# A change to a kernel

A Trainium2 kernel in raw Bass. Each change is traced through the code before it is run; then its result is given, and at the end why.

## The inputs

From the reference program:

~~~python
kernel_name = 'mk_conv_seq_d1_conv_nchw128_3d322e'
~~~

The reference program's inputs, by name, type and shape:

~~~text
x: float32 [32, 128, 56, 56]
L0_conv_w1: float32 [128, 128, 3, 3]
L0_conv_alpha1: float32 [1]
L0_conv_gamma1: float32 [128]
L0_conv_beta1: float32 [128]
L0_conv_w2: float32 [128, 128, 3, 3]
L0_conv_alpha2: float32 [1]
L0_conv_gamma2: float32 [128]
L0_conv_beta2: float32 [128]
~~~

## The kernel

This version passes the check below. Parts that the changes do not touch are left out, as marked.

~~~python
from contextlib import ExitStack
import concourse.bass as bass
import numpy as np
from concourse import mybir
F32 = mybir.dt.float32
F32R = mybir.dt.float32r
BF16 = mybir.dt.bfloat16
ALU = mybir.AluOpType
ACT = mybir.ActivationFunctionType
BN_EPS = 1e-5
Q_MIN, Q_MAX = -4.0, 3.0
ROUND = 12582912.0
SCALE = 24.0
SLOTS = 10
XBUFS = 7
ARENA_XBUFS = 6
KEPT = 4
HALVED = 2
def residual_block(nc, x, w1, alpha1, gamma1, beta1, w2, alpha2, gamma2, beta2, out):
    IMAGES, C, H, W = x.shape
    TAPS = w1.shape[2] * w1.shape[3]
    PIX = H * W
    GROUPS = 2
    G_TILES = 5
    TILES = GROUPS * G_TILES
    WINO = 4 * TILES
    N = TILES * W
    CHUNKS = [(40, 48), (48, 56)]
    NC = len(CHUNKS)
    PITCH = W + 1
    N_RUN = TILES * PITCH
    N_SIZE = (N_RUN + 7) // 8 * 8
    LEAD = 1
    M = 6
    PAIRS = M // 2
    QUAD = 4
    M_BANK = [[2, 4, 0, 6, 4, 2], [6, 4, 0, 2, 4, 6]]
    D_ROWS = H - WINO + 1
    D_PLANE = LEAD + D_ROWS * PITCH + 1
    P_PLANE = (LEAD + 2 * TILES * PITCH + 7) // 8 * 8
    D_SIZE = (D_PLANE + 7) // 8 * 8
    RELU_PARTS = [(WINO - 1, H), (0, WINO - 1)]
    NR = len(RELU_PARTS)
    SUMS = TAPS + 12
    WEIGHTS = TAPS + 15
    M_WEIGHT = [12, 15, 18, 21, 9, 6]
    NSQ = 3
    SUM_COLS = 4 + NC + 4
    COLS = SUM_COLS + NSQ
    SPILL = IMAGES - SLOTS
    STEPS = 2 * IMAGES
    AHEAD = 3
    PADS = 2 * (2 * PAIRS + 2) + 2
    LSQ_G = float(np.float32(1.0) / np.sqrt(np.float32(float(C * C * TAPS) * Q_MAX)))
# ... lines 55 to 57 left out
    y1_dram = nc.dram_tensor("conv1_spill", (SPILL, C, PIX), F32, kind="Internal").ap()
    y2_dram = nc.dram_tensor("conv2_spill", (SPILL, C, PIX), F32, kind="Internal").ap()
    with ExitStack() as ctx:
        def sb(name, shape, dt):
            return ctx.enter_context(nc.sbuf_tensor(name, shape, dt))
        def sem(name):
            return ctx.enter_context(nc.semaphore(name))
        slots = sb("slots", [C, SLOTS, W + PIX], F32)
        AT_W, AT_D = 0, PIX
        AT_QP = AT_D + 2 * D_SIZE + 2 * N_SIZE
        AT_V = AT_QP + 6 * N
        AT_P = AT_V + M * N
        TEMPS = AT_P + 2 * PAIRS * P_PLANE
        XBUF_AT = [AT_W, AT_QP + 6 * N - PIX, AT_V, AT_D, AT_P, TEMPS - PIX]
        size = TEMPS + 2 * N_SIZE
        assert WEIGHTS * C <= PIX and AT_D + PIX <= XBUF_AT[1] and 6 * N >= PIX
        assert AT_P + PIX <= AT_P + 3 * P_PLANE <= TEMPS - PIX
        base = (nc.sbuf_base + 31) // 32 * 32
        sb("plane_arena", [C, size], F32)
        def placed(name, n, dt, start):
            return nc.alloc_sbuf_tensor_at(name, [C, n], dt, offset=base + start * 4)
        w1T = nc.alloc_sbuf_tensor_at("w1T", [C, WEIGHTS, C], F32R, offset=base + AT_W * 4)
        w2_base = (nc.sbuf_base + 31) // 32 * 32
        sb("w2_arena", [C, PIX], F32)
        wT = [w1T, nc.alloc_sbuf_tensor_at("w2T", [C, WEIGHTS, C], F32R, offset=w2_base)]
        q_rows = placed("q_rows", 4 * N, F32, AT_QP)
        p_rows = placed("p_rows", 2 * N, F32, AT_QP + 4 * N)
        v_rows = placed("v_rows", M * N, F32, AT_V)
        v_plane = [[placed(f"v{k}_{part}", P_PLANE, F32R, AT_P + (2 * k + h) * P_PLANE) for k in range(PAIRS)]
                   for h, part in enumerate(("hi", "lo"))]
        d_plane = [placed(f"d_{part}", D_PLANE, F32R, AT_D + h * D_SIZE) for h, part in enumerate(("hi", "lo"))]
        m1, m3 = (placed(name, N_RUN, F32, AT_D + 2 * D_SIZE + k * N_SIZE) for k, name in enumerate(("m1", "m3")))
        d1, s1 = (placed(name, N_RUN, F32, TEMPS + k * N_SIZE) for k, name in enumerate(("d1", "s1")))
        xbuf = [placed(f"xbuf{b}", PIX, F32, XBUF_AT[b])[:, :] for b in range(ARENA_XBUFS)]
        xbuf.append(nc.alloc_sbuf_tensor_at("xbuf_w2", [C, PIX], F32, offset=w2_base)[:, :])
        ident = sb("ident", [C, C], BF16)
        alpha_in = sb("alpha_in", [C, 2], F32)
        gb = sb("gamma_beta", [C, 4], F32)
        alpha = sb("alpha_s", [C, 2], F32)
        alpha_squared = sb("alpha_squared", [C, 2], F32)
        tiny = sb("tiny", [C, 16], F32)
        minus_half = sb("minus_half", [C, 1], F32)
        affine = sb("affine", [C, 2, 2], F32)
        squares = sb("squares", [C, 2 * N], BF16)
        sums = [sb(f"sums{b}", [C, COLS], F32) for b in range(2)]
        totals = sb("totals", [C, 2, COLS], F32)
        minus_shift = sb("minus_shift", [C, 2], F32)
        psum = ctx.enter_context(nc.psum_tensor("conv_psum", [C, 8, 512], F32))
        w_raw = [slots[:, SLOTS - 1, W + k * C * TAPS:W + (k + 1) * C * TAPS] for k in range(2)]
        w_int = [slots[:, SLOTS - 2, W:W + C * SUMS // 2].bitcast(BF16),
                 nc.alloc_sbuf_tensor_at("w2_int", [C, SUMS * C], BF16,
                                         offset=w2_base + PIX * 4 - SUMS * C * 2)[:, :]]
        w_landed = [sem("w1_landed"), sem("w2_landed")]
        alpha_landed = sem("alpha_landed")
        small_landed = sem("small_landed")
        x0_top_landed = sem("x0_top_landed")
        x0_rest_landed = sem("x0_rest_landed")
        ident_zeroed = sem("ident_zeroed")
        ident_ready = sem("ident_ready")
        half_ready = sem("half_ready")
        pads_ready = sem("pads_ready")
        zeros_ready = sem("zeros_ready")
        dve_step = sem("dve_step")
        alpha_ready = sem("alpha_ready")
        w_int_ready = [sem("w1_int_ready"), sem("w2_int_ready")]
        transposed = sem("transposed")
        wT_ready = sem("wT_ready")
# ... lines 125 to 129 left out
        v_ready = sem("v_ready")
        hi_ready = [sem(f"hi{k}_ready") for k in range(PAIRS)]
        lo_ready = [sem(f"lo{k}_ready") for k in range(PAIRS)]
        direct_hi_ready = sem("direct_hi_ready")
        direct_lo_ready = sem("direct_lo_ready")
        relu_ready = sem("relu_ready")
        m_done = sem("m_done")
        outer_done = sem("outer_done")
        outer_rows_ready = sem("outer_rows_ready")
        m_copied = sem("m_copied")
        sums_ready = sem("sums_ready")
        rows_ready = sem("rows_ready")
        chunk_done = sem("chunk_done")
# ... lines 143 to 154 left out
        SR = 6
        RR = 4
        OR = 4
        OD = 2
        def slot(p, r0=0, r1=H):
            a, b = (r0 + 1) * W, (r1 + 1) * W
            if isinstance(p, int):
                return slots[:, p % SLOTS, a:b]
            return slots[:, bass.ds(p % SLOTS, 1), a:b].rearrange("c s n -> c (s n)")
        def every_fourth(p, r0):
            return slot(p, 0, WINO).rearrange("c (g r four w) -> c g r four w", g=GROUPS, four=4, w=W)[:, :, :, r0, :]
        def outer_two(p):
            rows = slot(p, 0, WINO).rearrange("c (r four w) -> c r four w", four=4, w=W)
            return rows[:, :, 0:4:3, :]
        def two_of_four(p, r0, first):
            rows = slot(p, r0, r0 + WINO).rearrange("c (r n) -> c r n", n=4 * W)
            return rows[:, :, first * W:(first + 2) * W]
        def dram_image(t, i):
            if isinstance(i, int):
                return t[i]
            return t[bass.ds(i, 1)].rearrange("b c n -> c (b n)")
        def rows_of(ap):
            return ap.rearrange("c (r w) -> c r w", w=W)
        def window(plane, r0, r1):
            at = LEAD + r0 * PITCH
            return plane[:, at:at + (r1 - r0) * PITCH].rearrange("c (r w) -> c r w", w=PITCH)[:, :, 0:W]
        def run_length(rows):
            return (rows * PITCH - 1 + 1) // 2 * 2
        def run(plane, r0, r1, shift):
            at = LEAD + r0 * PITCH + shift
            return plane[:, at:at + run_length(r1 - r0)]
        def bank_run(bank, rows):
            return psum[:, bank, 0:run_length(rows)]
        def bank_rows(bank, rows):
            at = bank * 512 - min(bank, 1)
            flat = psum.rearrange("c b n -> c (b n)")[:, at:at + rows * PITCH]
            col = min(bank, 1)
            return flat.rearrange("c (r w) -> c r w", w=PITCH)[:, :, col:col + W]
        def group_rows(bank):
            return psum[:, bank:bank + GROUPS, 0:G_TILES * PITCH].rearrange("c g (r w) -> c g r w", w=PITCH)[:, :, :, 0:W]
        G_RUN = run_length(G_TILES)
        def group_runs(bank):
            return psum[:, bank:bank + GROUPS, 0:G_RUN]
        def chunk_bank(b, j):
            return M_BANK[1 - b][0] + j
        def grouped(ap):
            return ap.rearrange("c (g n) -> c g n", g=GROUPS)[:, :, 0:G_RUN]
        def rows_in_group(ap, grp):
            return ap[:, grp * G_TILES * PITCH:(grp + 1) * G_TILES * PITCH].rearrange(
                "c (r w) -> c r w", w=PITCH)[:, :, 0:W]
        def pair_window(half, k):
            return window(v_plane[half][k], 0, 2 * TILES)
        def pair_rows(k):
            return rows_of(v_rows[:, 2 * k * N:2 * (k + 1) * N])
        W_LOTS = [[(0, 8), (8, 9), (9, 17), (17, SUMS)], [(0, 8), (8, 16), (16, SUMS)]]
        W_BANK = [[0, 1, 4, 5], [2, 3, 0]]
        EXPLICIT = 10
        TAKES = 6
        def w_bank(k, h):
            return psum[:, W_BANK[k][h], :].bitcast(BF16)
        def clip_taps(k):
            return nc.vector.tensor_scalar(w_raw[k], w_raw[k], tiny[:, 2 + k:3 + k], Q_MAX, ALU.mult, ALU.min)
        def round_taps(k):
            return nc.vector.tensor_scalar(w_raw[k], w_raw[k], Q_MIN, ROUND, ALU.max, ALU.add)
        def integer_taps(k):
            return nc.vector.tensor_scalar(w_int[k][:, 0:TAPS * C].rearrange("o (t c) -> o c t", t=TAPS),
                                           w_raw[k].rearrange("o (c t) -> o c t", t=TAPS),
                                           ROUND, None, ALU.subtract)
        SUM_OPS = 6
        def sum_taps(k, n):
            g0, g1, g2 = (w_int[k][:, kh * 3 * C:(kh + 1) * 3 * C] for kh in range(3))
            a, b, c, d = (w_int[k][:, (TAPS + 3 * j) * C:(TAPS + 3 * j + 3) * C] for j in range(4))
            out, in0, scalar, in1 = ((b, g2, 1.0, g0), (d, g2, 4.0, g0), (a, g1, 1.0, b), (b, g1, -1.0, b),
                                     (c, g1, 2.0, d), (d, g1, -2.0, d))[n]
            return nc.vector.scalar_tensor_tensor(out=out, in0=in0, scalar=scalar, in1=in1, op0=ALU.mult, op1=ALU.add)
        TURN = SLOTS - KEPT
        FINAL = ([(2 * SPILL + q, (2 * SPILL + q) % IMAGES, None) for q in range(TURN)]
                 + [(2 * SPILL + k % TURN, (SPILL + k) % IMAGES, k) for k in range(SPILL)]
                 + [(2 * SPILL + q, (2 * SPILL + q) % IMAGES, None) for q in range(TURN, SLOTS)])
        def parts_of(j):
            return [(0, H)] if j < IMAGES - HALVED else [(0, H // 2), (H // 2, H)]
        PARTS_BEFORE = [sum(len(parts_of(i)) for i in range(j)) for j in range(IMAGES + 1)]
        def stored(j):
            return out_stored[j % XBUFS], 16 * sum(len(parts_of(i)) for i in range(j % XBUFS, j + 1, XBUFS))
        block = ctx.enter_context(nc.Block())
        @block.sync
        def _(sp):
            def squared_through(g):
                sp.wait_ge(squared, g * NSQ + (NSQ + 1))
            for k, a in enumerate((alpha1, alpha2)):
                sp.dma_start(alpha_in[:, k:k + 1], a.rearrange("(a n) -> a n", a=1).to_broadcast([C, 1])
                             ).then_inc(alpha_landed, 16)
            sp.dma_start(w_raw[0], w1.rearrange("o c a b -> o (c a b)")).then_inc(w_landed[0], 16)
            top = (WINO - 1) * W
            sp.dma_start(slot(0, WINO - 1, H), xi[0, :, top:PIX]).then_inc(x0_rest_landed, 16)
            sp.dma_start(slot(0, 0, WINO - 1), xi[0, :, 0:top]).then_inc(x0_top_landed, 16)
            sp.dma_start(slot(1), xi[1]).then_inc(x_landed[1], 16)
            sp.dma_start(w_raw[1], w2.rearrange("o c a b -> o (c a b)")).then_inc(w_landed[1], 16)
            sp.dma_start(slot(2), xi[2]).then_inc(x_landed[0], 16)
            def phase1_load(m, b, old=None, lot=None):
                sp.wait_ge(qp_ready, (m - 2) * 2 + 2)
                if isinstance(m, int) and m == SLOTS - 2:
                    sp.wait_ge(wT_ready, TAKES)
                if isinstance(m, int) and m == SLOTS - 1:
                    sp.wait_ge(w_int_ready[1], 1)
                if old is not None:
                    squared_through(old)
                    sp.wait_ge(y1_stored[b], lot * 16 + 16)
                sp.dma_start(slot(m), dram_image(xi, m)).then_inc(x_landed[b], 16)
            def phase1_store(k, b, lot):
                squared_through(k)
                if not (isinstance(lot, int) and lot == 0):
                    sp.wait_ge(y1_stored[b], lot * 16)
                sp.dma_start(dram_image(y1_dram, k), slot(k)).then_inc(y1_stored[b], 16)
            FIRST = SLOTS - AHEAD
            for k in range(FIRST):
# ... lines 271 to 280 left out
            for b in range(2):
                sp.wait_ge(y1_stored[b], 16 * (SPILL // 2))
            def phase2_load(m, b, old, lot):
                sp.wait_ge(relu_ready, (m - 2) * NR + NR)
                squared_through(old + IMAGES)
                sp.wait_ge(y2_stored[b], lot * 16 + 16)
                sp.dma_start(slot(m + SPILL), dram_image(y1_dram, old)).then_inc(y1_landed[b], 16)
            def phase2_store(k, b, lot):
                squared_through(k + IMAGES)
                if not (isinstance(lot, int) and lot == 0):
                    sp.wait_ge(y2_stored[b], lot * 16)
                sp.dma_start(dram_image(y2_dram, k), slot(k + SPILL)).then_inc(y2_stored[b], 16)
            for k in range(FIRST):
                phase2_store(k, k % 2, k // 2)
# ... lines 295 to 302 left out
            def load_residual(j):
                sp.dma_start(xbuf[j % XBUFS], xi[FINAL[j][1]]).then_inc(res_landed[j % XBUFS], 16)
            def load_y2(j):
                sp.wait_ge(*stored(j - TURN))
                sp.dma_start(slot(FINAL[j][0]), y2_dram[FINAL[j][2]]).then_inc(y2_landed[j % XBUFS], 16)
            sp.wait_ge(m_done, IMAGES * QUAD + 1)
            load_residual(0)
            sp.wait_ge(v_ready, STEPS * PAIRS)
            load_residual(1)
            for k in range(PAIRS):
                sp.wait_ge(lo_ready[k], STEPS)
            load_residual(2)
            sp.wait_ge(chunk_done, STEPS * NC)
            sp.wait_ge(sums_ready, STEPS * SR - 2)
            load_residual(3)
            sp.wait_ge(m_done, STEPS * QUAD)
            load_residual(4)
            for b in range(2):
                sp.wait_ge(y2_stored[b], 16 * (SPILL // 2))
            sp.wait_ge(outer_done, STEPS * OD)
            load_residual(5)
            load_residual(6)
# ... lines 325 to 329 left out
                    load_y2(j + TURN)
            for j in range(IMAGES - XBUFS, IMAGES):
                sp.wait_ge(*stored(j))
        @block.gpsimd
        def _(pool):
            nc.gpsimd.memset(minus_half[:, :], -0.5).then_inc(half_ready, 1)
            nc.gpsimd.memset(ident[:, :], 0.0).then_inc(ident_zeroed, 1)
            pool.wait_ge(ident_zeroed, 1)
            nc.gpsimd.affine_select(out=ident[:, :], in_=ident[:, :], compare_op=ALU.not_equal, fill=1.0, base=0,
                                    pattern=[[-1, C]], channel_multiplier=1).then_inc(ident_ready, 1)
            for plane in (*v_plane[0], *v_plane[1], *d_plane):
                nc.gpsimd.memset(plane[:, 0:LEAD].bitcast(F32), 0.0).then_inc(pads_ready, 1)
                rows = (plane.shape[1] - LEAD) // PITCH
                nc.gpsimd.memset(plane[:, LEAD:LEAD + rows * PITCH].rearrange("c (r w) -> c r w", w=PITCH)
                                 [:, :, W:PITCH].bitcast(F32), 0.0).then_inc(pads_ready, 1)
            for plane in d_plane:
                nc.gpsimd.memset(plane[:, D_PLANE - 1:D_PLANE].bitcast(F32), 0.0).then_inc(pads_ready, 1)
            def lo_of_pair(g, k):
                pool.wait_ge(hi_ready[k], g + 1)
                nc.gpsimd.tensor_tensor(pair_window(1, k), pair_rows(k), pair_window(0, k).bitcast(F32),
                                        ALU.subtract).then_inc(lo_ready[k], 1)
            pool.wait_ge(half_ready, 1)
            for k in range(2):
                lo_of_pair(k * IMAGES, 0)
                lo_of_pair(k * IMAGES, 1)
                with pool.Fori(k * IMAGES, (k + 1) * IMAGES - 1) as g:
                    pool.wait_ge(direct_lo_ready, g + 2)
                    lo_of_pair(g, 2)
                    lo_of_pair(g + 1, 0)
                    lo_of_pair(g + 1, 1)
                lo_of_pair((k + 1) * IMAGES - 1, 2)
                pool.wait_ge(var_ready, k + 1)
                nc.gpsimd.tensor_tensor(tiny[:, 1:2], tiny[:, 0:1], minus_half[:, :], ALU.pow).then_inc(powed, 1)
        @block.scalar
        def _(act):
            for k, v in enumerate((gamma1, beta1, gamma2, beta2)):
                act.dma_start(gb[:, k:k + 1], v.rearrange("(c n) -> c n", n=1)).then_inc(small_landed, 16)
            def take(k, h, first, end, plane, scale):
                n = end - first
                nc.scalar.activation(wT[k][:, first:end, :],
                                     w_bank(k, h)[:, plane * C:(plane + n) * C].rearrange("c (t o) -> c t o", o=C),
                                     ACT.Copy, scale=scale).then_inc(wT_ready, 1)
            def take_w1():
                act.wait_ge(transposed, 1)
                take(0, 0, 0, 8, 0, SCALE)
                act.wait_ge(transposed, 2)
                take(0, 1, 8, 9, 0, SCALE)
                take(0, 0, 9, 12, 0, SCALE / 4)
                act.wait_ge(transposed, 3)
                take(0, 2, 12, 18, 0, -SCALE / 6)
                take(0, 2, 18, 20, 6, SCALE / 24)
                act.wait_ge(transposed, 4)
                take(0, 3, 20, 24, 0, SCALE / 24)
# ... lines 383 to 393 left out
            def hi_pair(g, k):
                act.wait_ge(v_ready, g * PAIRS + (k + 1))
                if not (isinstance(g, int) and g == 0):
                    if k < 2:
                        act.wait_ge(m_done, g * QUAD + (2 * k + 2 - QUAD))
                    else:
                        act.wait_ge(outer_done, g * OD)
                nc.scalar.copy(pair_window(0, k), pair_rows(k)).then_inc(hi_ready[k], 1)
            def hi_direct(g, p):
                if not (isinstance(g, int) and g == 0):
                    act.wait_ge(chunk_done, g * NC)
                nc.scalar.copy(window(d_plane[0], 0, D_ROWS),
                               rows_of(slot(p + SLOTS, WINO - 1))).then_inc(direct_hi_ready, 1)
            def take_m(g, b, j):
                if not (isinstance(g, int) and g == 0):
                    act.wait_ge(sums_ready, g * SR + (2 * j + 2 - SR))
                act.wait_ge(m_done, g * QUAD + (2 * j + 1))
                nc.scalar.copy(grouped((m1, m3)[j][:, :]), group_runs(M_BANK[b][2 * j])).then_inc(m_copied, 1)
            def take_chunk(g, p, b, j):
                r0, r1 = CHUNKS[j]
                col = 4 + j
                act.wait_ge(chunk_done, g * NC + (j + 1))
                nc.scalar.activation(rows_of(slot(p + SLOTS, r0, r1)), bank_rows(chunk_bank(b, j), r1 - r0), ACT.Identity,
                                     accum_out=sums[b][:, col:col + 1]).then_inc(evac_done, 1)
            def square(g, p, b, phase, part, last=False):
                order = g * NSQ + (-1, 1, 2 if last else 3)[part]
                if part == 0 and isinstance(g, int) and g % IMAGES == 0:
                    order = g * NSQ
                if not (isinstance(order, int) and order == 0):
                    act.wait_ge(squared, order)
                if part == 0:
                    act.wait_ge(evac_done, g * NC + NC)
                    y, n = slot(p + 2 * SLOTS, WINO, H), (H - WINO) * W
                    into = squares[:, 0:n]
                elif part == 1:
                    act.wait_ge(rows_ready, g * RR + RR)
                    y, n = two_of_four(p + SLOTS, 0, 1), 2 * N
                    into = squares[:, 0:n].rearrange("c (r n) -> c r n", n=2 * W)
                else:
                    act.wait_ge(outer_rows_ready, g * OR + OR)
                    y, n = outer_two(p + SLOTS), 2 * N
                    into = squares[:, 0:n].rearrange("c (r two w) -> c r two w", two=2, w=W)
                col = SUM_COLS + part
                nc.scalar.activation(into, y, ACT.Square,
                                     bias=minus_shift[:, phase:phase + 1],
                                     accum_out=sums[b][:, col:col + 1]).then_inc(squared, 1)
            def relu(m, part):
                y = slot(m + SPILL, *RELU_PARTS[part])
                nc.scalar.activation(y, y, ACT.Relu, bias=affine[:, 0, 1:2],
                                     scale=affine[:, 0, 0:1]).then_inc(relu_ready, 1)
            def step(g, p, b, phase, first=False, last=False, input_ready=None, relu_next=None):
                take_m(g, b, 0)
                hi_pair(g, 2)
                if not last:
                    hi_pair(g + 1, 0)
                take_m(g, b, 1)
                if not first:
                    square(g - 1, p + (SLOTS - 1), 1 - b, phase, 2)
                if not last:
                    hi_pair(g + 1, 1)
                if relu_next is not None:
                    relu_next()
                if not last:
                    if not first:
                        act.wait_ge(totalled, g)
                    take_chunk(g + 1, p + 1, 1 - b, 0)
                square(g, p, b, phase, 1)
                if not last:
                    take_chunk(g + 1, p + 1, 1 - b, 1)
                    if input_ready is not None:
                        input_ready()
                        hi_direct(g + 2, p + 2)
                    square(g + 1, p + 1, 1 - b, phase, 0)
                if last:
                    square(g, p, b, phase, 2, last=True)
            def phase1(n, b, lot, **kind):
                def x_ready():
                    act.wait_ge(x_landed[b], lot * 16 + 16)
                step(n, n, b, 0, input_ready=x_ready, **kind)
            act.wait_ge(x0_rest_landed, 16)
            hi_direct(0, 0)
            take_w1()
            hi_pair(0, 0)
            hi_pair(0, 1)
            for j in range(NC):
                take_chunk(0, 0, 0, j)
            act.wait_ge(x_landed[1], 16)
            hi_direct(1, 1)
            act.wait_ge(shift_ready, 1)
            square(0, 0, 0, 0, 0)
            phase1(0, 0, 0, first=True)
            phase1(1, 1, 1)
            with act.Fori(1, (IMAGES - 2) // 2) as i:
                for b in range(2):
                    phase1(i * 2 + b, b, i + b)
            step(IMAGES - 2, IMAGES - 2, 0, 0)
            step(IMAGES - 1, IMAGES - 1, 1, 0, last=True)
            for h in range(3):
                take_w2(h)
            def phase2(m, b, first=False, last=False, landed=None, more=True):
                def relu_next():
                    if landed is not None:
                        act.wait_ge(y1_landed[b], landed * 16)
                    for part in range(NR):
                        relu(m + 2, part)
                def relu_over():
                    act.wait_ge(relu_ready, m * NR + 3 * NR)
                step(m + IMAGES, m + SPILL, b, 1, first, last, relu_over if more else None,
                     relu_next if more else None)
            act.wait_ge(affine_ready, 1)
            relu(0, 0)
            act.wait_ge(relu_ready, 1)
            hi_direct(IMAGES, SPILL)
            relu(0, 1)
            hi_pair(IMAGES, 0)
            relu(1, 0)
            hi_pair(IMAGES, 1)
            relu(1, 1)
            for j in range(NC):
                take_chunk(IMAGES, SPILL, 0, j)
            act.wait_ge(relu_ready, 2 * NR)
            hi_direct(IMAGES + 1, SPILL + 1)
            act.wait_ge(shift_ready, 2)
# ... lines 517 to 528 left out
            for j, (p, image, _) in enumerate(FINAL):
                for n, (r0, r1) in enumerate(parts_of(j)):
                    count = PARTS_BEFORE[j] + n + 1
                    act.wait_ge(added, count)
                    z = slot(p, r0, r1)
                    nc.scalar.activation(z, z, ACT.Relu, bias=affine[:, 1, 1:2]).then_inc(final_ready, 1)
                    act.wait_ge(final_ready, count)
                    if j >= XBUFS and n == 0:
                        act.wait_ge(*stored(j - XBUFS))
                    act.dma_start(oi[image][:, r0 * W:r1 * W], z).then_inc(out_stored[j % XBUFS], 16)
        @block.vector
        def _(dve):
            steps = [0]
            def link(ins):
                steps[0] += 1
                ins.then_inc(dve_step, 1)
                dve.wait_ge(dve_step, steps[0])
# ... lines 546 to 555 left out
            def stt(out, in0, scalar, in1):
                return nc.vector.scalar_tensor_tensor(out=out, in0=in0, scalar=scalar, in1=in1,
                                                      op0=ALU.mult, op1=ALU.add)
            def at_least(semaphore, count):
                if not (isinstance(count, int) and count == 0):
                    dve.wait_ge(semaphore, count)
            def q_of(j, n=1):
                return q_rows[:, :].rearrange("c (i f) -> c i f", f=4 * W)[:, :, j * W:(j + n) * W]
            def p_of(j):
                return p_rows[:, :].rearrange("c (i f) -> c i f", f=2 * W)[:, :, j * W:(j + 1) * W]
            def make_front(g, p, between=None):
                v = [rows_of(v_rows[:, k * N:(k + 1) * N]) for k in range(M)]
                at_least(v_ready, g * PAIRS)
                stt(q_rows[:, :], slot(p, -1, WINO - 1), -4.0, slot(p, 1, WINO + 1)).then_inc(qp_ready, 1)
                def first_pair():
                    dve.wait_ge(qp_ready, g * 2 + 1)
                    at_least(lo_ready[0], g)
                    nc.vector.tensor_tensor(v[0], q_of(2), q_of(1), ALU.add)
                    nc.vector.tensor_tensor(v[1], q_of(2), q_of(1), ALU.subtract).then_inc(v_ready, 1)
                def make_p():
                    nc.vector.tensor_tensor(p_rows[:, :].rearrange("c (i f) -> c i f", f=2 * W), two_of_four(p, 0, 2),
                                            two_of_four(p, 0, 0), ALU.subtract).then_inc(qp_ready, 1)
                if between is None:
                    first_pair()
                    make_p()
                else:
                    make_p()
                    first_pair()
                    between()
                dve.wait_ge(qp_ready, g * 2 + 2)
                at_least(lo_ready[1], g)
                stt(v[2], p_of(0), 2.0, p_of(1))
                stt(v[3], p_of(0), -2.0, p_of(1)).then_inc(v_ready, 1)
            def make_outer(g):
                at_least(lo_ready[2], g)
                both = v_rows[:, 4 * N:6 * N].rearrange("c (two r w) -> c r two w", two=2, w=W)
                q4 = q_rows[:, :].rearrange("c (i four w) -> c i four w", four=4, w=W)
                nc.vector.tensor_tensor(both, q4[:, :, 2:4, :], q4[:, :, 0:2, :], ALU.subtract).then_inc(v_ready, 1)
            def lo_direct(g, p):
                dve.wait_ge(direct_hi_ready, g + 1)
                nc.vector.tensor_tensor(window(d_plane[1], 0, D_ROWS), rows_of(slot(p, WINO - 1)),
                                        window(d_plane[0], 0, D_ROWS).bitcast(F32),
                                        ALU.subtract).then_inc(direct_lo_ready, 1)
            m2, m3_banks, m4 = ([group_runs(M_BANK[b][k]) for b in range(2)] for k in (1, 2, 3))
            d, s = grouped(d1[:, :]), grouped(s1[:, :])
            def first_difference(g, b):
                at_least(outer_rows_ready, g * OR - 2 if not (isinstance(g, int) and g == 0) else 0)
                dve.wait_ge(m_copied, g * 2 + 1)
                dve.wait_ge(m_done, g * QUAD + 2)
                nc.vector.tensor_tensor(s, grouped(m1[:, :]), m2[b], ALU.add).then_inc(sums_ready, 1)
                at_least(outer_rows_ready, g * OR)
                nc.vector.tensor_tensor(d, grouped(m1[:, :]), m2[b], ALU.subtract).then_inc(sums_ready, 1)
            def second_difference(g, b):
                dve.wait_ge(m_copied, g * 2 + 2)
                dve.wait_ge(m_done, g * QUAD + 4)
                nc.vector.tensor_tensor(m3_banks[b], grouped(m3[:, :]), m4[b], ALU.subtract).then_inc(sums_ready, 1)
                dve.wait_ge(sums_ready, g * SR + 3)
                nc.vector.tensor_tensor(m4[b], grouped(m3[:, :]), m4[b], ALU.add).then_inc(sums_ready, 1)
            def row(g, p, b, r, bank, scalar, in1, ready):
                for grp in range(GROUPS):
                    col = r + grp * (4 + NC)
                    in0 = psum[:, bank + grp, 0:G_TILES * PITCH].rearrange("c (r w) -> c r w", w=PITCH)[:, :, 0:W]
                    nc.vector.scalar_tensor_tensor(out=every_fourth(p, r)[:, grp, :, :], in0=in0, scalar=scalar,
                                                   in1=rows_in_group(in1, grp), op0=ALU.mult, op1=ALU.add,
                                                   accum_out=sums[b][:, col:col + 1]).then_inc(ready, 1)
            def inner_rows(g, p, b):
                row(g, p, b, 1, M_BANK[b][2], 2.0, d1, rows_ready)
                dve.wait_ge(sums_ready, g * SR + 4)
                row(g, p, b, 2, M_BANK[b][3], 4.0, s1, rows_ready)
                dve.wait_ge(rows_ready, g * RR + GROUPS)
                stt(d, m3_banks[b], 8.0, d).then_inc(sums_ready, 1)
                dve.wait_ge(rows_ready, g * RR + RR)
                stt(s, m4[b], 1.0, s).then_inc(sums_ready, 1)
            def outer_row(g, p, b, j):
                dve.wait_ge(outer_done, g * OD + (j + 1))
                dve.wait_ge(sums_ready, g * SR + SR)
                row(g, p, b, (0, 3)[j], M_BANK[b][QUAD + j], 1.0, (s1, d1)[j], outer_rows_ready)
            def add_totals(g, b, phase, last=False):
                dve.wait_ge(squared, g * NSQ + (NSQ if last else NSQ + 1))
                at_least(totalled, g)
                nc.vector.tensor_tensor(totals[:, phase, :], totals[:, phase, :], sums[b][:, :],
                                        ALU.add).then_inc(totalled, 1)
            def find_shift(g, phase):
                dve.wait_ge(evac_done, g * NC + NC)
                link(nc.vector.reduce_sum(tiny[:, 13:14], sums[0][:, 4:4 + NC], mybir.AxisListType.X))
                nc.vector.tensor_scalar(minus_shift[:, phase:phase + 1], tiny[:, 13:14], -1.0 / ((H - WINO) * W), None,
                                        ALU.mult).then_inc(shift_ready, 1)
            def step(g, p, b, phase, first=False, last=False, input_ready=None, extra=None):
                first_difference(g, b)
                second_difference(g, b)
                inner_rows(g, p, b)
                if not last:
                    make_outer(g + 1)
                if not first and not last:
                    add_totals(g - 1, 1 - b, phase)
                if extra is not None:
                    extra()
                if input_ready is not None:
                    input_ready()
                    make_front(g + 2, p + 2, lambda: outer_row(g, p, b, 0))
                    lo_direct(g + 2, p + 2)
                else:
                    outer_row(g, p, b, 0)
                outer_row(g, p, b, 1)
                if last:
                    add_totals(g - 1, 1 - b, phase)
            def batchnorm_affine(phase):
# ... lines 663 to 674 left out
                link(nc.vector.tensor_scalar(t, var, 0.0, alpha_squared[:, phase:phase + 1], ALU.max, ALU.mult))
                nc.vector.tensor_scalar(v, t, BN_EPS, None, ALU.add).then_inc(var_ready, 1)
                link(nc.vector.tensor_scalar(minus_mean, total, -1.0 / n, None, ALU.mult))
                dve.wait_ge(small_landed, 4 * 16)
# ... lines 679 to 684 left out
                nc.vector.tensor_scalar(affine[:, phase, 1:2], minus_mean, affine[:, phase, 0:1], be,
                                        ALU.mult, ALU.add).then_inc(affine_ready, 1)
            def phase1(n, b, lot, first=False, extra=None):
                def x_ready():
                    dve.wait_ge(x_landed[b], lot * 16 + 16)
                step(n, n, b, 0, first, input_ready=x_ready, extra=extra)
            def clip_w2():
                dve.wait_ge(w_landed[1], 16)
                link(clip_taps(1))
            def round_w2():
                link(round_taps(1))
            def integer_w2():
                integer_taps(1).then_inc(w_int_ready[1], 1)
            def sum_w2(n):
                def one():
                    if n == 0:
                        dve.wait_ge(w_int_ready[1], 1)
                    if n < SUM_OPS - 1:
                        link(sum_taps(1, n))
                    else:
                        sum_taps(1, n).then_inc(w_int_ready[1], 1)
                return one
            dve.wait_ge(w_landed[0], 16)
            link(clip_taps(0))
            link(round_taps(0))
            integer_taps(0).then_inc(w_int_ready[0], 1)
            lo_direct(0, 0)
            dve.wait_ge(w_int_ready[0], 1)
            for n in range(SUM_OPS - 1):
                link(sum_taps(0, n))
            sum_taps(0, SUM_OPS - 1).then_inc(w_int_ready[0], 1)
            dve.wait_ge(zeros_ready, 2)
            dve.wait_ge(x0_top_landed, 16)
# ... lines 718 to 720 left out
            make_front(1, 1)
            find_shift(0, 0)
            lo_direct(1, 1)
            phase1(0, 0, 0, first=True)
            phase1(1, 1, 1, extra=clip_w2)
            phase1(2, 0, 1, extra=round_w2)
            phase1(3, 1, 2, extra=integer_w2)
            for n in range(4, EXPLICIT):
                phase1(n, n % 2, n // 2 + n % 2, extra=sum_w2(n - 4))
            with dve.Fori(EXPLICIT // 2, (IMAGES - 2) // 2) as i:
                for b in range(2):
                    phase1(i * 2 + b, b, i + b)
            step(IMAGES - 2, IMAGES - 2, 0, 0)
            step(IMAGES - 1, IMAGES - 1, 1, 0, last=True)
            add_totals(IMAGES - 1, 1, 0, last=True)
            batchnorm_affine(0)
            def phase2(m, b, first=False):
                def relu_over():
                    dve.wait_ge(relu_ready, m * NR + 3 * NR)
                step(m + IMAGES, m + SPILL, b, 1, first, input_ready=relu_over)
            lo_direct(IMAGES, SPILL)
            dve.wait_ge(relu_ready, NR)
            make_front(IMAGES, SPILL)
            make_outer(IMAGES)
            dve.wait_ge(relu_ready, 2 * NR)
            make_front(IMAGES + 1, SPILL + 1)
            find_shift(IMAGES, 1)
# ... lines 748 to 771 left out
        def _(pe):
            def transpose_lot(k, h):
                first, end = W_LOTS[k][h]
                for t in range(first, end):
                    last = nc.tensor.transpose(w_bank(k, h)[:, (t - first) * C:(t - first + 1) * C],
                                               w_int[k][:, t * C:(t + 1) * C], ident[:, :])
                last.then_inc(transposed, 1)
            def product(g, b, w, k):
                for grp in range(GROUPS):
                    for kw in range(3):
                        for half in range(2):
                            r0 = (k % 2) * TILES + grp * G_TILES
                            last = nc.tensor.matmul(bank_run(M_BANK[b][k] + grp, G_TILES),
                                                    w[:, M_WEIGHT[k] + kw, :],
                                                    run(v_plane[half][k // 2], r0, r0 + G_TILES, kw - 1),
                                                    start=(kw == 0 and half == 0),
                                                    stop=(kw == 2 and half == 1))
                return last
            def inner_products(g, b, w):
                first_step = isinstance(g, int) and g == 0
                for k in range(QUAD):
                    if k == 0:
                        pe.wait_ge(lo_ready[0], g + 1)
                    if k == 2:
                        pe.wait_ge(lo_ready[1], g + 1)
                    if k == 3:
                        pe.wait_ge(evac_done, g * NC + NC)
                    if not first_step:
                        if k == 0:
                            pe.wait_ge(sums_ready, g * SR)
                        if k == 1:
                            pe.wait_ge(outer_rows_ready, g * OR - 2)
                        if k == 3:
                            pe.wait_ge(outer_rows_ready, g * OR)
                    product(g, b, w, k).then_inc(m_done, 1)
            def outer_products(g, b, w, last=False):
                pe.wait_ge(lo_ready[2], g + 1)
                pe.wait_ge(sums_ready, g * SR + 2)
                product(g, b, w, QUAD).then_inc(outer_done, 1)
                if last:
                    pe.wait_ge(m_copied, g * 2 + 1)
                else:
                    pe.wait_ge(evac_done, g * NC + 2 * NC)
                product(g, b, w, QUAD + 1).then_inc(outer_done, 1)
            taps = sorted(((kh, kw) for kh in range(3) for kw in range(3)), key=lambda t: t != (1, 1))
            def chunk(g, b, j, w):
                if j == 0:
                    pe.wait_ge(direct_lo_ready, g + 1)
                    if not (isinstance(g, int) and g % IMAGES == 0):
                        pe.wait_ge(m_copied, g * 2 - 1)
                for n, (kh, kw) in enumerate(taps):
                    r0 = CHUNKS[j][0] + kh - 1
                    r1 = min(H, CHUNKS[j][1] + kh - 1)
                    for half in range(2):
                        last = nc.tensor.matmul(bank_run(chunk_bank(b, j), r1 - r0),
                                                w[:, kh * 3 + kw, :],
                                                run(d_plane[half], r0 - WINO + 1, r1 - WINO + 1, kw - 1),
                                                start=(n == 0 and half == 0), stop=(n == TAPS - 1 and half == 1))
                last.then_inc(chunk_done, 1)
            def chunks(g, b, w):
                for j in range(NC):
                    chunk(g, b, j, w)
            def convolve(g, b, w):
                inner_products(g, b, w)
                chunks(g + 1, 1 - b, w)
                outer_products(g, b, w)
            pe.wait_ge(ident_ready, 1)
            pe.wait_ge(w_int_ready[0], 1)
            transpose_lot(0, 0)
            transpose_lot(0, 1)
            pe.wait_ge(wT_ready, 2)
            pe.wait_ge(pads_ready, PADS)
            chunk(0, 0, 0, wT[0])
            pe.wait_ge(w_int_ready[0], 2)
            transpose_lot(0, 2)
            transpose_lot(0, 3)
            chunk(0, 0, 1, wT[0])
            pe.wait_ge(wT_ready, TAKES)
            convolve(0, 0, wT[0])
            convolve(1, 1, wT[0])
# ... lines 852 to 856 left out
            outer_products(IMAGES - 1, 1, wT[0], last=True)
            pe.wait_ge(w_int_ready[1], 2)
            pe.wait_ge(sums_ready, IMAGES * SR)
            for h in range(3):
                transpose_lot(1, h)
            pe.wait_ge(wT_ready, 2 * TAKES)
            chunks(IMAGES, 0, wT[1])
            with pe.Fori(IMAGES // 2, IMAGES - 1) as i:
# ... lines 865 to 869 left out
_INS = ["x", "L0_conv_w1", "L0_conv_alpha1", "L0_conv_gamma1", "L0_conv_beta1",
        "L0_conv_w2", "L0_conv_alpha2", "L0_conv_gamma2", "L0_conv_beta2"]
def kernel(**inputs):
# ... lines 873 to 876 left out
    for name in _INS:
        a = np.ascontiguousarray(inputs[name])
        arrays[f"in_{name}"] = a
        args.append(nc.dram_tensor(f"in_{name}", a.shape, mybir.dt.from_np(a.dtype), kind="ExternalInput").ap())
    o = nc.dram_tensor("out", arrays["in_x"].shape, F32, kind="ExternalOutput").ap()
# ... lines 882 to 885 left out
~~~

## The check

Each version is built for the chip and then run in the instruction-level simulator with its race detector on. The run must end, and the outputs must be finite and agree with the reference within bounds. A version can fail by a data race, a semaphore race, a deadlock, NaN or inf, wrong values, a read of memory that it has not written, or a refusal by the build. The simulator fills memory that was never written with NaN and refuses most reads of bytes that still belong to an earlier tile.

## Change 1, to the kernel above

~~~diff
--- before.py
+++ after.py
@@ -41,6 +41,7 @@
     D_SIZE = (D_PLANE + 7) // 8 * 8
     RELU_PARTS = [(WINO - 1, H), (0, WINO - 1)]
     NR = len(RELU_PARTS)
+    SPLIT = CHUNKS[0][1] + 1
     SUMS = TAPS + 12
     WEIGHTS = TAPS + 15
     M_WEIGHT = [12, 15, 18, 21, 9, 6]
@@ -63,14 +64,15 @@
         def sem(name):
             return ctx.enter_context(nc.semaphore(name))
         slots = sb("slots", [C, SLOTS, W + PIX], F32)
-        AT_W, AT_D = 0, PIX
-        AT_QP = AT_D + 2 * D_SIZE + 2 * N_SIZE
+        AT_W, AT_QP = 0, PIX
         AT_V = AT_QP + 6 * N
-        AT_P = AT_V + M * N
+        AT_D = AT_V + 4 * N
+        AT_V2 = AT_D + 2 * D_SIZE + 2 * N_SIZE
+        AT_P = AT_V2 + 2 * N
         TEMPS = AT_P + 2 * PAIRS * P_PLANE
-        XBUF_AT = [AT_W, AT_QP + 6 * N - PIX, AT_V, AT_D, AT_P, TEMPS - PIX]
+        XBUF_AT = [AT_W, AT_QP, AT_V, AT_P - PIX, AT_P, TEMPS - PIX]
         size = TEMPS + 2 * N_SIZE
-        assert WEIGHTS * C <= PIX and AT_D + PIX <= XBUF_AT[1] and 6 * N >= PIX
+        assert WEIGHTS * C <= PIX <= 6 * N and AT_V + PIX <= AT_P - PIX
         assert AT_P + PIX <= AT_P + 3 * P_PLANE <= TEMPS - PIX
         base = (nc.sbuf_base + 31) // 32 * 32
         sb("plane_arena", [C, size], F32)
@@ -82,7 +84,7 @@
         wT = [w1T, nc.alloc_sbuf_tensor_at("w2T", [C, WEIGHTS, C], F32R, offset=w2_base)]
         q_rows = placed("q_rows", 4 * N, F32, AT_QP)
         p_rows = placed("p_rows", 2 * N, F32, AT_QP + 4 * N)
-        v_rows = placed("v_rows", M * N, F32, AT_V)
+        v_rows = [placed("v_inner_rows", 4 * N, F32, AT_V), placed("v_outer_rows", 2 * N, F32, AT_V2)]
         v_plane = [[placed(f"v{k}_{part}", P_PLANE, F32R, AT_P + (2 * k + h) * P_PLANE) for k in range(PAIRS)]
                    for h, part in enumerate(("hi", "lo"))]
         d_plane = [placed(f"d_{part}", D_PLANE, F32R, AT_D + h * D_SIZE) for h, part in enumerate(("hi", "lo"))]
@@ -97,6 +99,7 @@
         alpha_squared = sb("alpha_squared", [C, 2], F32)
         tiny = sb("tiny", [C, 16], F32)
         minus_half = sb("minus_half", [C, 1], F32)
+        minus_round = sb("minus_round", [C, 1], F32)
         affine = sb("affine", [C, 2, 2], F32)
         squares = sb("squares", [C, 2 * N], BF16)
         sums = [sb(f"sums{b}", [C, COLS], F32) for b in range(2)]
@@ -115,6 +118,8 @@
         ident_zeroed = sem("ident_zeroed")
         ident_ready = sem("ident_ready")
         half_ready = sem("half_ready")
+        minus_round_ready = sem("minus_round_ready")
+        w_rounded = [sem("w1_rounded"), sem("w2_rounded")]
         pads_ready = sem("pads_ready")
         zeros_ready = sem("zeros_ready")
         dve_step = sem("dve_step")
@@ -133,6 +138,9 @@
         direct_hi_ready = sem("direct_hi_ready")
         direct_lo_ready = sem("direct_lo_ready")
         relu_ready = sem("relu_ready")
+        first_relu_ready = sem("first_relu_ready")
+        first_hi_ready = sem("first_hi_ready")
+        first_lo_ready = sem("first_lo_ready")
         m_done = sem("m_done")
         outer_done = sem("outer_done")
         outer_rows_ready = sem("outer_rows_ready")
@@ -205,7 +213,9 @@
         def pair_window(half, k):
             return window(v_plane[half][k], 0, 2 * TILES)
         def pair_rows(k):
-            return rows_of(v_rows[:, 2 * k * N:2 * (k + 1) * N])
+            if k == 2:
+                return rows_of(v_rows[1][:, :])
+            return rows_of(v_rows[0][:, 2 * k * N:2 * (k + 1) * N])
         W_LOTS = [[(0, 8), (8, 9), (9, 17), (17, SUMS)], [(0, 8), (8, 16), (16, SUMS)]]
         W_BANK = [[0, 1, 4, 5], [2, 3, 0]]
         EXPLICIT = 10
@@ -217,9 +227,9 @@
         def round_taps(k):
             return nc.vector.tensor_scalar(w_raw[k], w_raw[k], Q_MIN, ROUND, ALU.max, ALU.add)
         def integer_taps(k):
-            return nc.vector.tensor_scalar(w_int[k][:, 0:TAPS * C].rearrange("o (t c) -> o c t", t=TAPS),
-                                           w_raw[k].rearrange("o (c t) -> o c t", t=TAPS),
-                                           ROUND, None, ALU.subtract)
+            return nc.scalar.activation(w_int[k][:, 0:TAPS * C].rearrange("o (t c) -> o c t", t=TAPS),
+                                        w_raw[k].rearrange("o (c t) -> o c t", t=TAPS),
+                                        ACT.Identity, bias=minus_round[:, :])
         SUM_OPS = 6
         def sum_taps(k, n):
             g0, g1, g2 = (w_int[k][:, kh * 3 * C:(kh + 1) * 3 * C] for kh in range(3))
@@ -309,10 +319,11 @@
             load_residual(0)
             sp.wait_ge(v_ready, STEPS * PAIRS)
             load_residual(1)
-            for k in range(PAIRS):
+            for k in range(2):
                 sp.wait_ge(lo_ready[k], STEPS)
+            sp.wait_ge(chunk_done, STEPS * NC)
             load_residual(2)
-            sp.wait_ge(chunk_done, STEPS * NC)
+            sp.wait_ge(lo_ready[2], STEPS)
             sp.wait_ge(sums_ready, STEPS * SR - 2)
             load_residual(3)
             sp.wait_ge(m_done, STEPS * QUAD)
@@ -333,6 +344,7 @@
         @block.gpsimd
         def _(pool):
             nc.gpsimd.memset(minus_half[:, :], -0.5).then_inc(half_ready, 1)
+            nc.gpsimd.memset(minus_round[:, :], -ROUND).then_inc(minus_round_ready, 1)
             nc.gpsimd.memset(ident[:, :], 0.0).then_inc(ident_zeroed, 1)
             pool.wait_ge(ident_zeroed, 1)
             nc.gpsimd.affine_select(out=ident[:, :], in_=ident[:, :], compare_op=ALU.not_equal, fill=1.0, base=0,
@@ -369,6 +381,10 @@
                 nc.scalar.activation(wT[k][:, first:end, :],
                                      w_bank(k, h)[:, plane * C:(plane + n) * C].rearrange("c (t o) -> c t o", o=C),
                                      ACT.Copy, scale=scale).then_inc(wT_ready, 1)
+            def integers(k):
+                act.wait_ge(minus_round_ready, 1)
+                act.wait_ge(w_rounded[k], 1)
+                integer_taps(k).then_inc(w_int_ready[k], 1)
             def take_w1():
                 act.wait_ge(transposed, 1)
                 take(0, 0, 0, 8, 0, SCALE)
@@ -472,6 +488,7 @@
                 step(n, n, b, 0, input_ready=x_ready, **kind)
             act.wait_ge(x0_rest_landed, 16)
             hi_direct(0, 0)
+            integers(0)
             take_w1()
             hi_pair(0, 0)
             hi_pair(0, 1)
@@ -483,7 +500,10 @@
             square(0, 0, 0, 0, 0)
             phase1(0, 0, 0, first=True)
             phase1(1, 1, 1)
-            with act.Fori(1, (IMAGES - 2) // 2) as i:
+            phase1(2, 0, 1)
+            integers(1)
+            phase1(3, 1, 2)
+            with act.Fori(2, (IMAGES - 2) // 2) as i:
                 for b in range(2):
                     phase1(i * 2 + b, b, i + b)
             step(IMAGES - 2, IMAGES - 2, 0, 0)
@@ -501,9 +521,18 @@
                 step(m + IMAGES, m + SPILL, b, 1, first, last, relu_over if more else None,
                      relu_next if more else None)
             act.wait_ge(affine_ready, 1)
-            relu(0, 0)
+            def relu_rows(r0, r1):
+                y = slot(SPILL, r0, r1)
+                return nc.scalar.activation(y, y, ACT.Relu, bias=affine[:, 0, 1:2], scale=affine[:, 0, 0:1])
+            def hi_rows(r0, r1):
+                return nc.scalar.copy(window(d_plane[0], r0 - (WINO - 1), r1 - (WINO - 1)), rows_of(slot(SPILL, r0, r1)))
+            relu_rows(WINO - 1, SPLIT).then_inc(first_relu_ready, 1)
+            act.wait_ge(first_relu_ready, 1)
+            act.wait_ge(chunk_done, IMAGES * NC)
+            hi_rows(WINO - 1, SPLIT).then_inc(first_hi_ready, 1)
+            relu_rows(SPLIT, H).then_inc(relu_ready, 1)
             act.wait_ge(relu_ready, 1)
-            hi_direct(IMAGES, SPILL)
+            hi_rows(SPLIT, H).then_inc(direct_hi_ready, 1)
             relu(0, 1)
             hi_pair(IMAGES, 0)
             relu(1, 0)
@@ -564,7 +593,7 @@
             def p_of(j):
                 return p_rows[:, :].rearrange("c (i f) -> c i f", f=2 * W)[:, :, j * W:(j + 1) * W]
             def make_front(g, p, between=None):
-                v = [rows_of(v_rows[:, k * N:(k + 1) * N]) for k in range(M)]
+                v = [rows_of(v_rows[0][:, k * N:(k + 1) * N]) for k in range(QUAD)]
                 at_least(v_ready, g * PAIRS)
                 stt(q_rows[:, :], slot(p, -1, WINO - 1), -4.0, slot(p, 1, WINO + 1)).then_inc(qp_ready, 1)
                 def first_pair():
@@ -580,15 +609,15 @@
                     make_p()
                 else:
                     make_p()
+                    between()
                     first_pair()
-                    between()
                 dve.wait_ge(qp_ready, g * 2 + 2)
                 at_least(lo_ready[1], g)
                 stt(v[2], p_of(0), 2.0, p_of(1))
                 stt(v[3], p_of(0), -2.0, p_of(1)).then_inc(v_ready, 1)
             def make_outer(g):
                 at_least(lo_ready[2], g)
-                both = v_rows[:, 4 * N:6 * N].rearrange("c (two r w) -> c r two w", two=2, w=W)
+                both = v_rows[1][:, :].rearrange("c (two r w) -> c r two w", two=2, w=W)
                 q4 = q_rows[:, :].rearrange("c (i four w) -> c i four w", four=4, w=W)
                 nc.vector.tensor_tensor(both, q4[:, :, 2:4, :], q4[:, :, 0:2, :], ALU.subtract).then_inc(v_ready, 1)
             def lo_direct(g, p):
@@ -692,9 +721,7 @@
                 dve.wait_ge(w_landed[1], 16)
                 link(clip_taps(1))
             def round_w2():
-                link(round_taps(1))
-            def integer_w2():
-                integer_taps(1).then_inc(w_int_ready[1], 1)
+                round_taps(1).then_inc(w_rounded[1], 1)
             def sum_w2(n):
                 def one():
                     if n == 0:
@@ -706,8 +733,7 @@
                 return one
             dve.wait_ge(w_landed[0], 16)
             link(clip_taps(0))
-            link(round_taps(0))
-            integer_taps(0).then_inc(w_int_ready[0], 1)
+            round_taps(0).then_inc(w_rounded[0], 1)
             lo_direct(0, 0)
             dve.wait_ge(w_int_ready[0], 1)
             for n in range(SUM_OPS - 1):
@@ -724,7 +750,7 @@
             phase1(0, 0, 0, first=True)
             phase1(1, 1, 1, extra=clip_w2)
             phase1(2, 0, 1, extra=round_w2)
-            phase1(3, 1, 2, extra=integer_w2)
+            phase1(3, 1, 2)
             for n in range(4, EXPLICIT):
                 phase1(n, n % 2, n // 2 + n % 2, extra=sum_w2(n - 4))
             with dve.Fori(EXPLICIT // 2, (IMAGES - 2) // 2) as i:
@@ -738,7 +764,14 @@
                 def relu_over():
                     dve.wait_ge(relu_ready, m * NR + 3 * NR)
                 step(m + IMAGES, m + SPILL, b, 1, first, input_ready=relu_over)
-            lo_direct(IMAGES, SPILL)
+            def lo_rows(r0, r1):
+                part = [window(plane, r0 - (WINO - 1), r1 - (WINO - 1)) for plane in d_plane]
+                return nc.vector.tensor_tensor(part[1], rows_of(slot(SPILL, r0, r1)), part[0].bitcast(F32),
+                                               ALU.subtract)
+            dve.wait_ge(first_hi_ready, 1)
+            lo_rows(WINO - 1, SPLIT).then_inc(first_lo_ready, 1)
+            dve.wait_ge(direct_hi_ready, IMAGES + 1)
+            lo_rows(SPLIT, H).then_inc(direct_lo_ready, 1)
             dve.wait_ge(relu_ready, NR)
             make_front(IMAGES, SPILL)
             make_outer(IMAGES)
@@ -815,8 +848,12 @@
                 product(g, b, w, QUAD + 1).then_inc(outer_done, 1)
             taps = sorted(((kh, kw) for kh in range(3) for kw in range(3)), key=lambda t: t != (1, 1))
             def chunk(g, b, j, w):
+                first_of_second = isinstance(g, int) and g == IMAGES
+                if first_of_second and j == 0:
+                    pe.wait_ge(first_lo_ready, 1)
+                elif first_of_second or j == 0:
+                    pe.wait_ge(direct_lo_ready, g + 1)
                 if j == 0:
-                    pe.wait_ge(direct_lo_ready, g + 1)
                     if not (isinstance(g, int) and g % IMAGES == 0):
                         pe.wait_ge(m_copied, g * 2 - 1)
                 for n, (kh, kw) in enumerate(taps):
~~~

### Trace

1. Hunks in order.
 - SPLIT = CHUNKS[0][1] + 1 = 49.
 - Arena: AT_QP, AT_V, AT_D and XBUF_AT are moved, AT_V2 is new, AT_P gets a new expression; the first arena assert is rewritten.
 - v_rows becomes an inner tensor (4N) and an outer tensor (2N).
 - New tensor minus_round; six new semaphores.
 - pair_rows picks the tensor by k. integer_taps moves from Vector to Scalar.
 - sync: the waits before load_residual(2) and (3) are exchanged.
 - gpsimd: memset of minus_round.
 - scalar: integers(0) and integers(1), phase1(2) and phase1(3) peeled, the loop from 2, and the first phase-2 relu/hi split at row 49.
 - vector: v_rows users, between() before first_pair(), w_rounded, integer_w2 removed, lo split at row 49.
 - tensor: chunk(IMAGES) waits on first_lo_ready for j=0 and on direct_lo_ready for j=1.

2. Arena, with H=W=56 (the chunks end at 56): PIX=3136, N=560, PITCH=57, N_SIZE=576, D_SIZE=976, P_PLANE=1144. In elements: w1T 0, q/p 3136..6496, v inner 6496..8736, d_hi 8736..9712, d_lo 9712..10688, m1 and m3 10688..11840, v outer 11840..12960, planes 12960..19824. Nothing overlaps. Asserts: 3072 <= 3136 <= 3360; 9632 <= 9824; 16096 <= 16392 <= 16688. All hold. Before, AT_P was 6240+3360+3360=12960, so the arena keeps its size.

3. Space in bytes: slots 127680, arena 83904, w2 arena 12544, squares 2240, ident 256 and about 340 of small tensors give about 226964. Against 229376 that leaves roughly 2.4 KB before padding, and minus_round adds 4 bytes plus padding. The Trainium skill's SBUF page also names a 16 KiB descriptor scratch, which the total of the passing code already exceeds; its treatment is not in the printed lines. This change adds next to nothing to that total.

4. Are the final residual buffers free when loaded? xbuf1 is 3136..6272, q/p, behind v_ready 3*STEPS. xbuf2 is 6496..9632, v inner plus d_hi: lo_ready[0], lo_ready[1] and chunk_done all precede it. xbuf3 is 9824..12960, d_lo, m1, m3 and v outer: chunk_done, then lo_ready[2] >= STEPS, then sums_ready STEPS*6-2, which is past the m3 reads of second_difference. xbuf4 (12960..16096) touches the first three planes, behind m_done, and xbuf5 the last three, behind outer_done. Closed by those waits.

5. Integer taps on Scalar. w_raw is ROUND+q, and bias -ROUND in one fp32 fused add gives q exactly, stored as bf16. The bias is written by the memset and awaited through minus_round_ready. Weight 1: round_taps increments w_rounded[0], Scalar increments w_int_ready[0] to 1, Vector waits for 1 before sum_taps, and its last sum makes 2. The two increments are ordered, so waits for 1 and 2 have one meaning each. Scalar issues hi_direct(0,0) before integers(0), so lo_direct(0,0) does not block. Closed.

6. Weight 2: clip in step 1, link, round in step 2, Scalar integers(1) after its step 2, sum_w2(0) in Vector step 4. Could integers(1) block? Vector reaches round_w2 after add_totals(1), needing squared >= 7: one before step 0, two in step 0, three in step 1, and square(1, part 2) in step 2. Scalar supplies the seventh before reaching integers(1). The load of slot 9 waits for w_int_ready[1] >= 1, which now follows the Scalar read of w_raw[1]. No cycle.

7. Peeled steps: the former i=1 gave (n=2,b=0,lot=1) and (n=3,b=1,lot=2), exactly the new calls. At n=2, x_landed[0] must reach 32, from images 2 and 4. The loop continues at i=2, n=4.

8. between() is now ahead of first_pair(). outer_row(g,..,0) waits for outer_done 2g+1 and sums_ready 6g+6. The first outer product needs lo_ready[2] >= g+1 and chunks(g+1), whose direct_lo_ready g+2 was made in the preceding step; sums_ready 6g+6 was made in inner_rows. None needs v_ready of g+2. The v_ready order stays outer(g+1), first pair(g+2), second pair(g+2). In the new v tensors each pair is still guarded by its own lo_ready. No deadlock.

9. Phase-2 entry counts. Scalar makes first_relu_ready 1, waits chunk_done IMAGES*2 (old readers of d planes are gone), makes first_hi_ready, then relu_ready 1, then direct_hi_ready IMAGES+1. Vector follows with first_lo_ready 1 and direct_lo_ready IMAGES+1. relu(0,1) makes relu_ready 2 = NR. The counts agree.

10. Do the first pieces cover what chunk 0 reads? Question: does `run(d_plane[half], r0 - WINO + 1, r1 - WINO + 1, kw - 1)` stay inside plane rows 0..9, i.e. image rows 39..48? For j=0, kh=2: r0=41, r1=49, so plane rows 2 to 10 exclusive. With kw=2, at = 1 + 2*57 + 1 = 116. run_length(8) = 456//2*2 = 456. The run covers elements 116..571.

11. Row 9's window is 514..569 and its pad is 570. Row 10 starts at LEAD + 10*57 = 571. So the matmuls of tap (2,2), for hi and for lo, read element 571, which is image row 49, column 0. It is rounding-up overrun; its product goes to bank column 455, the unused pad column of the last output row, so values are not harmed.

12. Who writes element 571? In d_plane[0], `hi_rows(SPLIT, H)`, whose window starts at 1+10*57 = 571. In d_plane[1], `lo_rows(SPLIT, H)` starts at the same element. What orders those with PE? For j=0 PE waits only for `first_lo_ready` 1, raised by lo_rows(39,49). Scalar issues hi_rows(SPLIT, H) after a wait on its own relu_ready, and Vector issues the second lo_rows after direct_hi_ready. Neither waits for PE, and PE takes direct_lo_ready IMAGES+1 only at j=1, after these reads. PE's earlier waits (sums_ready, wT_ready) concern older work. The architecture page of the Trainium skill says engines run independently and meet only through semaphores, so the pair is unordered in both planes.

13. Correction to the question in step 10: all useful rows are covered, but the run is one element longer than the 455 useful ones, and at shift +1 that element falls in row 10. Lower taps end sooner: kw=1 ends at 570, a pad written once at the start, and kh=1, kw=2 ends at 514, row 9, which is ready. Only tap (2,2) is affected, once, at g=IMAGES.

14. Remaining: relu_rows(49,56) against lo_rows(39,49) touch disjoint slot rows. Chunk 1 waits for the full lo. batchnorm_affine and take_w2 are partly left out, and nothing above rests on them.

15. Weighing: layout, counts and values hold. The one fault is the unordered one-element overlap at d_hi[571] and d_lo[571] between chunk 0's last tap and the second hi/lo pieces. The bytes do overlap and no wait orders the pair on any schedule, so the race detector is expected to report a data race at the start of phase 2.

Verdict before the run: it fails with a data race (chance of passing: 7 in 100).

### Result

The version failed with a data race.

~~~text
RaceCondition: Single-core race (core 0)
READ(d_hi_61) without proper synchronization with prior op WRITE(d_hi_61) which is Activation instruction #374, but this READ is only synchronized with Activation instructions through #372.
Prior Instruction I-1188 : ACT TensorCopy wait:S[relu_ready]>=1 out=[dt.float32r@d_hi_61_set+571:[[971, 128], [57, 7], [1, 56]]] in=[dt.float32@slots_set+9184:[[31920, 128], [1, 392]]]  update:S[direct_hi_ready]++1
Current Instruction I-4649 :  PE Matmult out=[dt.float32@conv_psum_set+3072:[[4096, 128], [1, 456]]] in=[dt.float32r@d_hi_61_set+116:[[971, 128], [1, 456]], dt.float32r@w2T_50_set+1024:[[3072, 128], [1, 128]]] start_tensor_calc=False stop_tensor_calc=False tile_size=(128, 128) tile_position=(0, 0) 
~~~

## Trying a fix

Steps 10 to 13 found this fault. The message's PE read, `d_hi` from 116 over 456 elements, ends at 571, where I-1188 begins its `[57, 7]` rows; `SPLIT` must leave row 49 in the first piece, for both `d_hi` and `d_lo`.

~~~diff
--- before.py
+++ after.py
@@ -42,5 +42,5 @@
     RELU_PARTS = [(WINO - 1, H), (0, WINO - 1)]
     NR = len(RELU_PARTS)
-    SPLIT = CHUNKS[0][1] + 1
+    SPLIT = CHUNKS[0][1] + 2
     SUMS = TAPS + 12
     WEIGHTS = TAPS + 15
~~~

With `SPLIT` 50 the second pieces start at element 628, past 571, and `first_lo_ready` covers both first pieces, with every element chunk 0 reads. Chunk 1 still waits for `direct_lo_ready`. No count or space total moves, and `take_chunk` overwrites rows 40 to 47 only after the first piece was read. The remaining risk is a phase-2 or final-load fault that this race hid; the recounted waits there hold. Chance of passing: 89 in 100.

The patched version passed the check.

The run confirms the one-line patch in the simulator; the patched version was not run on a chip. It cures the fault and keeps the split: chunk 0 now waits for one more row, row 49, and the second pieces shrink to six rows. "`SPLIT` must leave row 49 in the first piece" is too strong: a `direct_lo_ready` wait before tap (2,2) would also order the reads.

## Why change 1 failed

A wait for a piece covers only the writes that are ordered before that piece's increment. A reader whose rounded run reaches into a piece written later needs a wait that comes after that later write as well, unless the later write itself waits for the read and the extra elements are unused. The rule comes from the message, which asks for synchronization with the prior write of the bytes read. Before the change, chunk 0 waited for `direct_lo_ready` at g+1, which was raised after the whole plane was written.

On a chip (not run) the unordered read would be real. By the code its product lands in column 455, while `bank_rows` reads 399 to 454 in the last row, so the output values would be unharmed.

The trace in hindsight. The forecast before the first run was right, and by the reported cause. Step 10 decided it by working out the run's range, step 12 found the writer and the missing wait, and step 13 narrowed it to tap (2,2).

The same overlap in d_lo, named in step 15, was not reported; the patched version, where the first piece reaches row 49, does not have it. Its pass in the simulator also bears out what the trace says on space, on deadlock in steps 6 and 8, and on buffer reuse. Step 3 left the builder's scratch treatment open.

To carry over. When a wait for a whole buffer is split into waits for pieces, compute the first and last element each reader really touches, with tap shift and length rounding, and see that its waits cover every piece in that range.
